# A change to a kernel

A Trainium2 kernel in raw Bass. Each change is traced through the code before it is run; then its result is given, and at the end why.

## The inputs

From the reference program:

~~~python
kernel_name = 'mk_conv_preact_d4_conv_nhwc256_r2_0079f7'
~~~

The reference program's inputs, by name, type and shape:

~~~text
x: float32 [4, 96, 96, 128]
L0_conv_W_qkv: float32 [128, 384]
L0_conv_b_qkv: float32 [384]
L0_conv_W_proj: float32 [128, 128]
L0_conv_b_proj: float32 [128]
L1_conv_w: float32 [3, 3, 4, 128]
L1_conv_b: float32 [128]
L1_conv_gamma: float32 [128]
L1_conv_beta: float32 [128]
L2_conv_w1: float32 [1, 1, 128, 32]
L2_conv_b1: float32 [1, 1, 1, 32]
L2_conv_w2: float32 [3, 3, 128, 32]
L2_conv_b2: float32 [1, 1, 1, 32]
L2_conv_w3: float32 [1, 1, 128, 1]
L2_conv_b3: float32 [1, 1, 1, 1]
L3_conv_w1: float32 [1, 1, 128, 32]
L3_conv_b1: float32 [1, 1, 1, 32]
L3_conv_w2: float32 [3, 3, 128, 32]
L3_conv_b2: float32 [1, 1, 1, 32]
L3_conv_w3: float32 [1, 1, 128, 1]
L3_conv_b3: float32 [1, 1, 1, 1]
~~~

## The kernel

This version passes the check below. Parts that the changes do not touch are left out, as marked.

~~~python
from contextlib import ExitStack
import numpy as np
import concourse.bass as bass
from concourse import mybir
F32 = mybir.dt.float32
F32R = mybir.dt.float32r
ALU = mybir.AluOpType
ACT = mybir.ActivationFunctionType
AX = mybir.AxisListType
P = 128
SIDE = 96
IMG = SIDE * SIDE
BANK = 512
HEADS, HD, WIN = 8, 16, 64
QUAD = 4 * WIN
ROW_STEPS = SIDE // 16
STEPS = ROW_STEPS * ROW_STEPS
ROLL = 4
FAR = 3.0e38
TR = 4
TILE = TR * SIDE
# ... lines 22 to 37 stand in the diff
    inv = (1.0 / 10000.0 ** (np.arange(4, dtype=np.float32) / 4)).astype(np.float32)
    c = np.arange(P)
    d = c % HD
    n = np.arange(WIN)
    pos = np.where((d < 8)[:, None], (n // 8)[None], (n % 8)[None]).astype(np.float32)
# ... lines 43 to 50 left out
def wait(eng, sem, n):
    if not isinstance(n, int) or n > 0:
        eng.wait_ge(sem, n)
class Chain:
    def __init__(self, eng, sem):
        self.eng, self.sem, self.n = eng, sem, 0
    def __call__(self, ins):
        self.n += 1
        ins.then_inc(self.sem, 1)
        self.eng.wait_ge(self.sem, self.n)
class Shared:
    def __init__(self, nc, ctx, images):
        self.nc, self.ctx, self.images = nc, ctx, images
# ... lines 64 to 70 stand in the diff
        self.bank = [self.psum[:, i, :] for i in range(8)]
    def sb(self, ctx, name, shape, dt=F32):
        return ctx.enter_context(self.nc.sbuf_tensor(name, shape, dt))
    def sem(self, name):
        self.sems.append(self.nc.alloc_semaphore(name=name))
        return self.sems[-1]
# ... lines 77 to 82 left out
def split_product(nc, out, w_hi, w_lo, x_hi, x_lo, start=True, stop=True):
    nc.tensor.matmul(out, w_hi, x_hi, start=start, stop=False)
    nc.tensor.matmul(out, w_hi, x_lo, start=False, stop=False)
    return nc.tensor.matmul(out, w_lo, x_hi, start=False, stop=stop)
def as_f32(ap):
    return ap.bitcast(F32)
LOAD_T = 8
LOAD_RING = 3
CHUNKS = 2 * LOAD_RING
def load_stage(sh, x_dram, const_dram):
    nc = sh.nc
    rounds = sh.tokens // (LOAD_RING * LOAD_T * P)
    with ExitStack() as ctx:
        raw = sh.sb(ctx, "load_raw", [P, LOAD_RING, LOAD_T, P])
        const_in = sh.sem("load_const_in")
        raw_in = [sh.sem(f"load_raw_in{i}") for i in range(LOAD_RING)]
        turned, kept, counted = sh.sem("load_turned"), sh.sem("load_kept"), sh.sem("load_counted")
# ... lines 100 to 102 left out
        def _(sp):
            sp.dma_start(sh.const[:, :], const_dram).then_inc(const_in, 16)
# ... lines 105 to 149 left out
def group_norm_stage(sh, tag, chunks, centre_only=False):
    nc, B = sh.nc, sh.images
    with ExitStack() as ctx:
        agg = sh.sb(ctx, f"{tag}_agg", [P, B, 2])
        t1, t2, t3 = (sh.sb(ctx, f"{tag}_t{i}", [P, B]) for i in range(3))
        chain, asked, rooted = sh.sem(f"{tag}_chain"), sh.sem(f"{tag}_asked"), sh.sem(f"{tag}_rooted")
        averaged, to_average = sh.sem(f"{tag}_averaged"), sh.sem(f"{tag}_to_average")
        mean_ps, var_ps = sh.bank[0][:, 0:B], sh.bank[1][:, 0:B]
# ... lines 158 to 160 left out
        def _(pe):
            pe.wait_ge(to_average, 1)
            nc.tensor.matmul(mean_ps, gavg, t3[:, :], start=True, stop=True).then_inc(averaged, 1)
            pe.wait_ge(to_average, 2)
            nc.tensor.matmul(var_ps, gavg, t2[:, :], start=True, stop=True).then_inc(averaged, 1)
        @block.scalar
        def _(act):
            act.wait_ge(asked, 1)
            nc.scalar.activation(t2[:, :], t1[:, :], ACT.Sqrt).then_inc(rooted, 1)
        @block.vector
        def _(dve):
# ... lines 172 to 174 left out
            nc.vector.tensor_copy(t3[:, :], agg[:, :, 0]).then_inc(to_average, 1)
            dve.wait_ge(averaged, 1)
# ... lines 177 to 179 left out
            nc.vector.tensor_tensor(t2[:, :], t1[:, :], agg[:, :, 1], ALU.add).then_inc(to_average, 1)
            dve.wait_ge(averaged, 2)
            def act_sqrt(out, v):
                dve.sem_inc(asked, 1)
                dve.wait_ge(rooted, 1)
# ... lines 185 to 190 left out
class BlockRow:
# ... lines 192 to 198 left out
    def ahead(self, j, images):
        n = (self.number * ROW_STEPS + j + 3) % (images * STEPS)
        return n // STEPS, n * QUAD
    def tile_before(self, i):
# ... lines 203 to 209 stand in the diff
        tables = sh.sb(ctx, "at_tables", [P, T_END])
        bias = sh.sb(ctx, "at_bias", [P, 6])
        b_out = sh.sb(ctx, "at_b_out", [P, 1])
        w_v, w_p = w[:, 4 * P:5 * P], w[:, 5 * P:6 * P]
# ... lines 214 to 221 left out
        top = [sh.sb(ctx, f"at_top{p}", [P, HEADS]) for p in range(2)]
        total = [sh.sb(ctx, f"at_total{p}", [P, HEADS]) for p in range(2)]
        inv = [[sh.sb(ctx, f"at_inv{i}{p}", [P, HEADS]) for p in range(2)] for i in range(2)]
        o_buf = [sh.sb(ctx, f"at_o{i}", [P, 16 * SIDE]) for i in range(2)]
        ps_q, ps_k, ps_s, ps_t, ps_p = sh.bank[0], sh.bank[1], sh.psum[:, 3:5, :], sh.bank[5:7], sh.bank[7]
        ps_v, ps_o = sh.bank[2][:, 0:QUAD], sh.bank[2][:, QUAD:2 * QUAD]
        s = {n: sh.sem(f"at_{n}") for n in (
            "w_in", "bv_done", "b_out", "zeroed", "xn", "v", "k",
# ... lines 230 to 236 stand in the diff
            prologue()
            for b in range(B):
                for r in range(ROW_STEPS):
                    row = BlockRow(b, r)
                    for j in range(ROW_STEPS):
# ... lines 242 to 245 left out
        def _(sp):
            sp.dma_start(w[:, :], w_dram).then_inc(s["w_in"], 16)
            sp.dma_start(bias[:, :], b_dram).then_inc(s["w_in"], 16)
            sp.dma_start(tables[:, :], tables_dram).then_inc(s["w_in"], 16)
            sp.wait_ge(s["zeroed"], 5)
            def spread(q, i):
# ... lines 252 to 255 left out
                    sp.dma_start(k_bd[i][HD * h:HD * (h + 1), h % (HEADS // 2), :],
                                 k_r[i][HD * h:HD * (h + 1), :]).then_inc(kbd_in[i], 16)
            def prologue():
                spread(0, 0)
# ... lines 260 to 272 stand in the diff
        def _(pool):
            for i in range(3):
                pool.memset(v_bd[i][:, :, :, :], 0.0).then_inc(s["zeroed"], 1)
            for i in range(2):
                pool.memset(k_bd[i][:, :, :], 0.0).then_inc(s["zeroed"], 1)
            def rotate_k(q, i):
# ... lines 279 to 281 left out
                nc.gpsimd.tensor_tensor(k_r[i][:, :], turn[2][:, :], turn[3][:, :],
                                        ALU.add).then_inc(s["k_r"], 1)
            def rotate_q(q, i):
                pool.wait_ge(s["q_kept"], q + 1)
                for m, at in ((0, T_CQ), (1, T_SQ)):
                    grid = turn[m][:, :].rearrange("p (w n) -> p w n", w=4)
# ... lines 288 to 293 left out
                nc.gpsimd.tensor_tensor(q_r[i][:, :], turn[0][:, :], turn[1][:, :],
                                        ALU.add).then_inc(s["q_r"], 1)
# ... lines 296 to 299 left out
            def step(n, j, row):
                i = j % 2
                rotate_k(n + 2, i)
                for p in range(2):
                    pool.wait_ge(s["inv"], 2 * n + p + 1)
                    nc.gpsimd.tensor_tensor(
                        prob[i][p][:, :, :], prob[i][p][:, :, :],
                        inv[i][p][:, :].unsqueeze(2).broadcast_to([P, HEADS, WIN]),
                        ALU.mult).then_inc(s["normed"], 1)
# ... lines 309 to 311 left out
        def _(act):
            act.wait_ge(s["w_in"], 48)
            act.wait_ge(s["zeroed"], 3)
            act.sem_inc(s["copied"], 2)
            act.sem_inc(s["o_buf"], 1)
            def normalise_x(q, i, image, col):
                wait(act, s["qk"], q - 1)
                wait(act, s["v"], q - 1)
                nc.scalar.activation(xn[i][:, :], sh.x[:, bass.ds(col, QUAD)], ACT.Identity,
                                     scale=sh.gscale[:, bass.ds(image, 1)],
                                     bias=sh.gshift[:, bass.ds(image, 1)]).then_inc(s["xn"], 1)
            def keep_v(q, k):
# ... lines 324 to 326 left out
                for half in range(2):
                    rows = slice(WIN * half, WIN * (half + 1))
# ... lines 329 to 339 left out
            def keep_o(n, half, j):
# ... lines 341 to 344 left out
                for e in range(2):
                    src = ps_o[:, 2 * WIN * e:2 * WIN * (e + 1)].rearrange("p (f i j) -> p i j f", f=2, j=8)
# ... lines 347 to 386 left out
        def _(dve):
# ... lines 388 to 390 left out
            dve.sem_inc(s["added"], 1)
# ... lines 392 to 402 left out
            def step(n, j, row):
                i = j % 2
                dve.wait_ge(s["scores"], n + 1)
                for p in range(2):
                    src = ps_s[:, :, QUAD * p:QUAD * (p + 1)].rearrange("p b (h m) -> p b h m", m=WIN)
# ... lines 408 to 410 left out
                    if row.masked:
                        table = tables[:, T_LIM:T_LIM + WIN].unsqueeze(1).unsqueeze(1).broadcast_to(split)
                        nc.vector.tensor_tensor(out, src, table, ALU.min).then_inc(s["limited"], 1)
                        src = out
# ... lines 415 to 446 left out
        def _(pe):
# ... lines 448 to 453 left out
            def project_in(q, i):
# ... lines 455 to 457 left out
                for m in (2, 3, 0, 1):
                    out = (ps_q, ps_k)[m // 2][:, m % 2 * QUAD:(m % 2 + 1) * QUAD]
                    for half in range(2):
                        part = slice(P // 2 * half, P // 2 * (half + 1))
# ... lines 462 to 477 left out
            def score(n, i):
# ... lines 479 to 481 left out
                for wdw in range(4):
                    p = wdw // 2
                    rows = slice(WIN * (wdw % 2), WIN * (wdw % 2 + 1))
# ... lines 485 to 517 left out
            def project(row, i):
                pe.wait_ge(s["o_buf"], row.number * ROW_STEPS + 1)
                pe.wait_ge(s["added"], row.number * 4 - 3 + i)
# ... lines 521 to 532 left out
            def tail(row):
                n = B * STEPS - 1
                turn_probs(n, 1)
                weigh(n, 2)
# ... lines 537 to 790 stand in the diff
            act.wait_ge(s["asked"], 1)
# ... lines 792 to 806 stand in the diff
            link(nc.vector.tensor_tensor(mean[:, :], mean[:, :], both[:, :, 0], ALU.subtract))
            link(nc.vector.tensor_tensor(mean[:, :], mean[:, :], mean[:, :], ALU.mult))
            link(nc.vector.tensor_tensor(both[:, :, 1], mean[:, :], agg[:, :, 1], ALU.add))
            dve.wait_ge(s["averaged"], 2)
            link(nc.vector.tensor_copy(total[:, :], total_ps))
            def act_sqrt(out, v):
                dve.sem_inc(s["asked"], 1)
                dve.wait_ge(s["rooted"], 1)
            rsqrt_steps(nc, link, act_sqrt, scale[:, :], total[:, 1:2], t1[:, :], t2[:, :], 1e-5)
            dve.wait_ge(s["gb_in"], 16)
            link(nc.vector.tensor_tensor(scale[:, :], scale[:, :], gb[:, 0:1], ALU.mult))
            link(nc.vector.tensor_tensor(t1[:, :], total[:, 0:1], scale[:, :], ALU.mult))
            nc.vector.tensor_tensor(shift[:, :], gb[:, 1:2], t1[:, :], ALU.subtract).then_inc(s["ready"], 1)
# ... lines 820 to 829 stand in the diff
                                           sh.x[:, t * TILE:(t + 1) * TILE]).then_inc(s["counted"], 1)
W_1, W_1B, W_B1, W_B2, W_3R, W_3C, W_B3, W_SMALL = 0, 32, 160, 161, 162, 290, 291, 292
W_E, W_D, W_END = W_SMALL, W_SMALL + 9 * 32, W_SMALL + 9 * 32 + 9 * P
STRIP_T = 4
STRIP = STRIP_T * TILE
STRIP_ROWS = STRIP_T * TR
IMG_STRIPS = TILES // STRIP_T
BLOCKS = 4
Z_BANKS = 5
X_RING = 9
A_RING = 3
GROUP_RING = 3 * STRIP_T
OLD_RING = (2, 3, 4)
R_RING = (5, 3, 3, 2)
ROWS_RING = 2
# ... lines 845 to 847 left out
def block_rows(i):
    return slice(32 * i, 32 * (i + 1))
def stack_stage(sh, tag, w_dram, x_dram, out_dram=None):
    nc = sh.nc
    strips = sh.images * IMG_STRIPS
    tiles = strips * STRIP_T
    with ExitStack() as ctx:
        def sb(name, shape, dt=F32):
            return sh.sb(ctx, f"{tag}_{name}", shape, dt)
        m1_b = sb("m1_b", [P, sh.images, P])
        m3 = sb("m3", [P, P])
        taps = sb("taps", [P, W_END - W_SMALL])
# ... lines 860 to 863 left out
        s = {n: sh.sem(f"{tag}_{n}") for n in (
            "w_in", "taps_in", "chain", "pe_chain", "grids_zeroed", "a_zeroed", "s1", "a",
            "top", "bottom", "z", "f", "x_scaled", "updated", "counted")}
        conv, delta, lower, upper, shifted, old_kept = (
            [sh.sem(f"{tag}_{n}{i}") for i in range(3)] for n in (
                "conv", "delta", "lower", "upper", "shifted", "old_kept"))
        relu = [sh.sem(f"{tag}_relu{q}") for q in range(BLOCKS)]
        x_in = [sh.sem(f"{tag}_x_in{i}") for i in range(3)]
        x_out = [sh.sem(f"{tag}_x_out{i}") for i in range(2)]
        rows_in = [[sh.sem(f"{tag}_rows{q}_in{i}") for i in range(2)] for q in range(BLOCKS)]
        if out_dram is not None:
            s.update({n: sh.sem(f"{tag}_{n}") for n in ("out_turned", "out_kept")})
        with ExitStack() as prep:
# ... lines 877 to 879 left out
            c1, c3 = sh.sb(prep, f"{tag}_c1", [P, 1]), sh.sb(prep, f"{tag}_c3", [P, 1])
# ... lines 881 to 883 left out
            def _(sp):
                sp.dma_start(w[:, :], w_dram[:, 0:W_SMALL]).then_inc(s["w_in"], 16)
                sp.dma_start(taps[:, :], w_dram[:, W_SMALL:W_END]).then_inc(s["taps_in"], 16)
# ... lines 887 to 904 left out
            def _(dve):
# ... lines 906 to 910 left out
                for i in range(3):
                    dve.wait_ge(s["pe_chain"], 2 + i)
                    link(nc.vector.tensor_tensor(dm[:, i + 1, :], dm[:, i, :], sh.bank[1 + i][0:32, 0:P + 1], ALU.add))
                    own = slice(32 * i, 32 * (i + 1))
# ... lines 915 to 944 left out
        above, below = ([sb(f"{n}{i}", [P, GROUP_RING, PITCH]) for i in range(3)] for n in ("above", "below"))
        r = [sb(f"r{q}", [P, R_RING[q], TILE]) for q in range(BLOCKS)]
        rows = sb("rows", [P, ROWS_RING, STRIP_ROWS, SIDE])
        ps_z, ps_a, ps_f, ps_out = sh.bank[0:Z_BANKS], sh.bank[5][:, 0:TILE], sh.bank[6][:, 0:TILE], sh.bank[7][:, 0:TILE]
        result = sh.stats[:, 0:TILE]
        inner = slice(1, 1 + SIDE)
        def grid(ap):
            return ap.rearrange("p (g c) -> p g c", c=SIDE)
        def acc(k):
            return ps_z[k % Z_BANKS][:, 0:TILE]
# ... lines 955 to 958 left out
        def image(k):
            return slice(k // IMG_STRIPS, k // IMG_STRIPS + 1)
        def x_tile(t):
            return x[:, t // STRIP_T % X_RING, t % STRIP_T * TILE:(t % STRIP_T + 1) * TILE]
# ... lines 963 to 981 left out
            def load(k):
                if has(k):
                    if k >= X_RING:
                        sp.wait_ge(x_out[(k - X_RING) % 2], 16 * ((k - X_RING) // 2 + 1))
                    wait(sp, s["s1"], STRIP_T * (k - 3) + 1)
                    sp.dma_start(x[:, k % X_RING, :], x_dram[:, k * STRIP:(k + 1) * STRIP]).then_inc(x_in[k % 3], 16)
# ... lines 988 to 1045 left out
        def _(act):
# ... lines 1047 to 1059 left out
            def keep_r(k, q):
                if has(k):
# ... lines 1062 to 1068 left out
                    nc.scalar.activation(r[q][:, k % R_RING[q], :], acc(k), ACT.Relu,
                                         bias=b2[:, 0:1]).then_inc(relu[q], 1)
            def spread(k, i):
# ... lines 1072 to 1080 left out
                if final(k):
                    to = STRIP_T * (k + 1) % GROUP_RING
# ... lines 1083 to 1176 left out
        def _(pe):
            pe.wait_ge(s["taps_in"], 16)
            def dense(k, part):
                if not has(k):
                    return
                if part == 0:
                    pe.wait_ge(s["a"], STRIP_T * (k + 1))
                    if k >= Z_BANKS:
                        pe.wait_ge(relu[3], k - Z_BANKS + 1)
                if part == 1:
                    pe.wait_ge(s["top"], k + 1)
# ... lines 1188 to 1197 left out
            def fold(k, i):
                if not has(k):
                    return
                pe.wait_ge(upper[i], k + 1)
# ... lines 1202 to 1209 stand in the diff
            def mix(at):
                u = at - TURN_LAG - 1
                if out_dram is not None and has_tile(u):
                    pe.wait_ge(s["updated"], u + 1)
                    wait(pe, s["out_kept"], u)
                    for q in range(TILE // P):
                        last = nc.tensor.transpose(ps_out[:, q * P:(q + 1) * P], result[:, q * P:(q + 1) * P],
                                                   sh.const[:, C_ID:C_ID + P])
                    last.then_inc(s["out_turned"], 1)
                t = at + TILE_LEAD
                if has_tile(t):
                    k = t // STRIP_T
# ... lines 1222 to 1229 stand in the diff
                    if i == 0:
# ... lines 1231 to 1238 stand in the diff
                fold(k - 2, 0)
                mix(at)
                dense(k, 1)
                mix(at + 1)
                fold(k - 3, 1)
                mix(at + 2)
                dense(k, 2)
                fold(k - 4, 2)
                mix(at + 3)
def program(nc, x, const, at_w, at_b, at_tables, c1_w, c1_b, bn, w2, w3, out):
# ... lines 1249 to 1265 stand in the diff
        stack_stage(sh, "l2", w2, x_mid)
# ... lines 1267 to 1281 stand in the diff
    d = np.zeros((4, 32, 3, 3, 4, 32), np.float32)
    for c in range(4):
        row = (0, 1, 2, -1) if c < 2 else (4, 1, 2, 3)
        for block in range(4):
# ... lines 1286 to 1300 left out
def kernel(**inputs):
# ... lines 1302 to 1304 left out
    images = x.shape[0]
# ... lines 1306 to 1311 left out
    b = [bq[:P], bq[:P][partner], bq[P:2 * P], bq[P:2 * P][partner], bq[2 * P:],
         np.asarray(inputs["L0_conv_b_proj"])]
    arrays = {
        "x": x.reshape(-1, P),
        "const": constants(images),
# ... lines 1317 to 1324 stand in the diff
    }
    arrays = {f"in_{k}": np.ascontiguousarray(v) for k, v in arrays.items()}
    nc = bacc.Bacc("TRN2", target_bir_lowering=False, num_devices=1, dynamic_dma_scratch_size=1024)
    args = [nc.dram_tensor(k, v.shape, F32, kind="ExternalInput").ap() for k, v in arrays.items()]
# ... lines 1329 to 1332 left out
~~~

## The check

Each version is built for the chip and then run in the instruction-level simulator with its race detector on. The run must end, and the outputs must be finite and agree with the reference within bounds. A version can fail by a data race, a semaphore race, a deadlock, NaN or inf, wrong values, a read of memory that it has not written, or a refusal by the build. The simulator fills memory that was never written with NaN and refuses most reads of bytes that still belong to an earlier tile.

## Change 1, to the kernel above

~~~diff
--- before.py
+++ after.py
@@ -22,16 +22,16 @@
 TILES = IMG // TILE
 PITCH = SIDE + 2
 C_ID, C_GAVG = 0, 128
-C_SAME, C_OWN, C_END = 256, 352, 592
+C_SAME, C_OWN, C_END = 256, 384, 608
 T_CQ, T_SQ, T_CK, T_SK, T_LIM, T_END = 0, 64, 128, 192, 256, 320
 def constants(images):
     c = np.arange(P)
     out = np.zeros((P, C_END), np.float32)
     out[:, C_ID:C_ID + P] = np.eye(P)
     out[:, C_GAVG:C_GAVG + P] = (c[:, None] // 4 == c[None] // 4) * 0.25
-    rows, own = np.arange(OUT_P), np.arange(2 * P - CB)
-    out[:OUT_P, C_SAME:C_SAME + OUT_P] = (rows[:, None] % CB == rows[None] % CB) / np.float32(FIT)
-    out[:OUT_P, C_OWN:C_END] = (rows[:, None] % CB == own[None] - (P - CB)) / np.float32(FIT)
+    own = np.arange(2 * P - QUARTER)
+    out[:, C_SAME:C_SAME + P] = (c[:, None] % QUARTER == c[None] % QUARTER) / np.float32(4)
+    out[:, C_OWN:C_END] = (c[:, None] % QUARTER == own[None] - (P - QUARTER)) / np.float32(4)
     return out
 def attention_tables():
     out = np.zeros((P, T_END), np.float32)
@@ -64,7 +64,7 @@
         self.tokens = images * IMG
         self.sems = []
         self.const = self.sb(ctx, "const", [P, C_END])
-        self.stats = self.sb(ctx, "stats", [P, max(images * BLOCKS_C * 24, TILE)])
+        self.stats = self.sb(ctx, "stats", [P, max(images * TILES * 6, TILE)])
         self.gscale = self.sb(ctx, "gscale", [P, images])
         self.gshift = self.sb(ctx, "gshift", [P, images])
         self.psum = ctx.enter_context(nc.psum_tensor("banks", [P, 8, BANK], F32))
@@ -203,7 +203,7 @@
         if self.r == 0:
             return (self.b - 1) * TILES + ((ROW_STEPS - 1) * 4 + 1 + i) % TILES
         return self.b * TILES + (self.r - 1) * 4 + 1 + i
-def attention_stage(sh, w_dram, b_dram, tables_dram, x_rows):
+def attention_stage(sh, w_dram, b_dram, tables_dram):
     nc, B = sh.nc, sh.images
     with ExitStack() as ctx:
         w = sh.sb(ctx, "at_w", [P, 6 * P])
@@ -230,7 +230,7 @@
             "qk", "k_turned", "q_kept", "q_turned",
             "q_r", "k_r", "v_bd", "scores", "limited", "top", "shifted", "exped", "summed", "inv",
             "normed", "turned", "copied", "pv", "o_buf", "projected", "added",
-            "counted", "gathered")}
+            "counted")}
         kbd_in = [sh.sem(f"at_kbd_in{i}") for i in range(2)]
         last_step = B * STEPS + 2
         def all_steps(eng, prologue, step, tail):
@@ -260,13 +260,7 @@
                 spread(1, 1)
             def step(n, j, row):
                 spread(n + 2, j % 2)
-                at = row.r * ROW_STEPS + j - ROW_STEPS
-                if row.b and at >= 0 and at % 2 == 0 and at // 2 < ROW_COPIES:
-                    sp.wait_ge(s["added"], TILES * row.b + 1)
-                    to, source = row_copy(sh, x_rows, row.b - 1, at // 2)
-                    sp.dma_start(to, source).then_inc(s["gathered"], 16)
             all_steps(sp, prologue, step, lambda row: None)
-            sp.wait_ge(s["gathered"], 16 * ROW_COPIES * (B - 1))
             sp.wait_ge(kbd_in[0], 128 * (last_step // 2))
             sp.wait_ge(kbd_in[1], 128 * (last_step // 2))
         @block.gpsimd
@@ -537,254 +531,165 @@
                 for i in range(4):
                     project(row, i)
             all_steps(pe, prologue, step, tail)
-FIT = 6
-SPAN = FIT + 2
-CB = 16
-BLOCKS_C = P // CB
-GROUPS = SIDE // FIT
-HALF = GROUPS // 2
-ROW_AT = (0, 1, 7, 2, 3, 4, 5, 6)
-OUT_P = FIT * CB
-C1_BANKS = 6
-C1_RING = 3
-ROW_COPIES = SPAN + 2
-def row_copy(sh, x_rows, b, n):
-    image = sh.x[:, b * IMG:(b + 1) * IMG].rearrange("p (r c) -> p r c", c=SIDE)
-    r = ROW_AT[n] if n < SPAN else (0, SPAN - 1)[n - SPAN]
-    g0, g1 = (1 if r == 0 else 0), (GROUPS - 1 if r == SPAN - 1 else GROUPS)
-    top = FIT * g0 - 1 + r
-    if n >= SPAN:
-        g0, g1, top = (0, 1, 0) if r == 0 else (GROUPS - 1, GROUPS, SIDE - 1)
-    return (x_rows[b, ROW_AT.index(r), :, g0:g1, :], image[:, top:top + FIT * (g1 - g0 - 1) + 1:FIT, :])
-def conv1_stage(sh, w_dram, b_dram, x_rows, y_dram):
+C1_T = 4
+C1_ROWS = C1_T * TR
+C1_SPAN = C1_T * TILE
+C1_GROUPS = IMG // C1_SPAN
+QUARTER = P // 4
+Y_RING = 3
+def conv1_stage(sh, w_dram, b_dram, y_dram):
     nc, B = sh.nc, sh.images
-    units = B * BLOCKS_C
-    halves, tiles = 2 * units, 4 * units
-    w_cols = BLOCKS_C * 3 * OUT_P
+    groups = B * C1_GROUPS
     with ExitStack() as ctx:
-        w_hi = sh.sb(ctx, "c1_w_hi", [P, BLOCKS_C, 3, OUT_P], F32R)
-        w_lo = sh.sb(ctx, "c1_w_lo", [P, BLOCKS_C, 3, OUT_P], F32R)
-        bias = sh.sb(ctx, "c1_bias", [OUT_P, BLOCKS_C])
-        scale, mean, minus = (sh.sb(ctx, f"c1_{n}", [P, BLOCKS_C * B]) for n in ("scale", "mean", "minus"))
-        pick = sh.sb(ctx, "c1_pick", [P, BLOCKS_C, SPAN, CB])
-        raw = sh.sb(ctx, "c1_raw", [P, 2, GROUPS, SIDE])
-        ring_hi = sh.sb(ctx, "c1_ring_hi", [P, C1_RING, HALF, PITCH], F32R)
-        ring_lo = sh.sb(ctx, "c1_ring_lo", [P, C1_RING, HALF, PITCH], F32R)
-        y = sh.sb(ctx, "c1_y", [P, 2, GROUPS, SIDE])
-        w = y[:, :, :, :].rearrange("p u g c -> p (u g c)")[:, 0:w_cols]\
-            .rearrange("p (b t m) -> p b t m", b=BLOCKS_C, t=3)
-        mean_ps, scale_ps = sh.bank[6][:, 0:BLOCKS_C * B], sh.bank[7][:, 0:BLOCKS_C * B]
+        w = sh.sb(ctx, "c1_w", [P, 3, 3, QUARTER])
+        bias = sh.sb(ctx, "c1_bias", [P, 4])
+        scale = sh.sb(ctx, "c1_scale", [P, 4 * B])
+        pick = sh.sb(ctx, "c1_pick", [P, 4, 4, QUARTER])
+        y = sh.sb(ctx, "c1_y", [P, Y_RING, 4, TILE])
+        scale_ps = sh.bank[7][:, 0:4 * B]
         s = {n: sh.sem(f"c1_{n}") for n in (
-            "w_in", "b_in", "gathered", "w_hi", "w_lo", "chain", "picked", "spread", "tables", "zeroed", "padded", "hi", "lo",
-            "conv", "y_kept", "counted")}
-        x_in, y_out = ([sh.sem(f"c1_{n}{i}") for i in range(2)] for n in ("x_in", "y_out"))
-        def where(u):
-            return u // BLOCKS_C, u % BLOCKS_C
-        def column(u):
-            b, cb = where(u)
-            return slice(cb * B + b, cb * B + b + 1)
+            "w_in", "b_in", "picked", "spread", "tables", "centred", "conv", "y_kept", "counted")}
+        y_out = [sh.sem(f"c1_y_out{i}") for i in range(Y_RING)]
+        def quarter(i):
+            return slice(QUARTER * i, QUARTER * (i + 1))
         block = ctx.enter_context(nc.Block())
         @block.sync
         def _(sp):
-            sp.dma_start(w, w_dram).then_inc(s["w_in"], 16)
+            sp.dma_start(w[:, :, :, :].rearrange("p a b m -> p (a b m)"), w_dram).then_inc(s["w_in"], 16)
             sp.dma_start(bias[:, :], b_dram).then_inc(s["b_in"], 16)
-            def load(u):
-                if u >= units:
-                    return
-                b, cb = where(u)
-                if u >= 2:
-                    sp.wait_ge(s["lo"], 2 * (u - 1))
-                if u == (B - 1) * BLOCKS_C:
-                    sp.wait_ge(s["gathered"], 16 * ROW_COPIES)
-                sp.dma_start(raw[:, u % 2, :, :].rearrange("p g c -> p (g c)"),
-                             x_rows[b, :, CB * cb:CB * (cb + 1)].rearrange("r c g x -> r c (g x)"))\
-                    .then_inc(x_in[u % 2], 16)
-            for u in range(3):
-                load(u)
-            for u in range(units):
-                load(u + 3)
-                if u < ROW_COPIES:
-                    to, source = row_copy(sh, x_rows, B - 1, u)
-                    sp.dma_start(to, source).then_inc(s["gathered"], 16)
-                b, cb = where(u)
-                sp.wait_ge(s["y_kept"], 4 * (u + 1))
-                sp.dma_start(y_dram[b, CB * cb:CB * (cb + 1)].rearrange("c i g x -> i c (g x)"),
-                             y[0:OUT_P, u % 2, :, :].rearrange("p g x -> p (g x)")).then_inc(y_out[u % 2], 16)
-            for i in range(2):
-                sp.wait_ge(y_out[i], 16 * (units // 2))
+            for g in range(groups):
+                for r in range(4):
+                    sp.wait_ge(s["y_kept"], 4 * g + r + 1)
+                    sp.dma_start(y_dram[quarter(r), g * C1_SPAN:(g + 1) * C1_SPAN].rearrange("j (c n) -> c j n", c=C1_T),
+                                 y[:, g % Y_RING, r, :]).then_inc(y_out[g % Y_RING], 16)
+            for i in range(Y_RING):
+                sp.wait_ge(y_out[i], 64 * ((groups - i + Y_RING - 1) // Y_RING))
         @block.gpsimd
         def _(pool):
-            nc.gpsimd.memset(as_f32(ring_hi[:, :, :, :]), 0.0)
-            nc.gpsimd.memset(as_f32(ring_lo[:, :, :, :]), 0.0).then_inc(s["zeroed"], 1)
-            pool.wait_ge(s["zeroed"], 1)
-            pool.wait_ge(s["tables"], 1)
-            for u in range(units):
-                pool.wait_ge(x_in[u % 2], 16 * (u // 2 + 1))
-                for n, (r, g) in enumerate(((0, 0), (SPAN - 1, GROUPS - 1))):
-                    part = slice(CB * ROW_AT.index(r), CB * (ROW_AT.index(r) + 1))
-                    wait(pool, s["padded"], 2 * u + n)
-                    nc.gpsimd.tensor_copy(raw[part, u % 2, g, :], mean[part, column(u)].broadcast_to([CB, SIDE]))\
-                        .then_inc(s["padded"], 1)
+            for g in range(groups):
+                b = g // C1_GROUPS
+                at = sh.x[:, g * C1_SPAN:(g + 1) * C1_SPAN]
+                nc.gpsimd.tensor_scalar(at, at, sh.gshift[:, b:b + 1], None, ALU.add).then_inc(s["centred"], 1)
         @block.scalar
         def _(act):
-            act.wait_ge(s["w_in"], 16)
-            for cb in range(BLOCKS_C):
-                nc.scalar.activation(w_hi[:, cb], w[:, cb], ACT.Copy).then_inc(s["w_hi"], 1)
-            act.wait_ge(s["zeroed"], 1)
             act.wait_ge(s["tables"], 1)
             act.wait_ge(s["b_in"], 16)
-            def hi(h):
-                if h >= halves:
-                    return
-                u = h // 2
-                if h % 2 == 0:
-                    act.wait_ge(x_in[u % 2], 16 * (u // 2 + 1))
-                    act.wait_ge(s["padded"], 2 * (u + 1))
-                wait(act, s["conv"], 2 * (h - C1_RING + 1))
-                nc.scalar.activation(ring_hi[:, h % C1_RING, :, 1:1 + SIDE],
-                                     raw[:, u % 2, h % 2 * HALF:(h % 2 + 1) * HALF, :], ACT.Identity,
-                                     bias=minus[:, column(u)]).then_inc(s["hi"], 1)
-            def keep_y(t):
-                u, g = t // 4, t % 4 * 4
-                act.wait_ge(s["conv"], t + 1)
-                if t % 4 == 0:
-                    act.wait_ge(s["w_lo"], BLOCKS_C)
-                    if u >= 2:
-                        act.wait_ge(y_out[u % 2], 16 * (u // 2))
-                        act.wait_ge(s["counted"], 4 * (u - 1))
-                b, cb = where(u)
-                nc.scalar.activation(y[0:OUT_P, u % 2, g:g + 4, :],
-                                     sh.bank[t % C1_BANKS][0:OUT_P, 0:TILE].rearrange("p (g c) -> p g c", c=SIDE),
-                                     ACT.Identity, scale=scale[0:OUT_P, column(u)],
-                                     bias=bias[:, cb:cb + 1]).then_inc(s["y_kept"], 1)
-            hi(0)
-            hi(1)
-            for h in range(halves):
-                hi(h + 2)
-                keep_y(2 * h)
-                keep_y(2 * h + 1)
+            for g in range(groups):
+                b = g // C1_GROUPS
+                if g >= Y_RING:
+                    act.wait_ge(y_out[g % Y_RING], 64 * (g // Y_RING))
+                    act.wait_ge(s["counted"], 4 * (g - Y_RING + 1))
+                for r in range(4):
+                    act.wait_ge(s["conv"], 4 * g + r + 1)
+                    nc.scalar.activation(y[:, g % Y_RING, r, :], sh.bank[4 * (g % 2) + r][:, 0:TILE], ACT.Identity,
+                                         scale=scale[:, r * B + b:r * B + b + 1], bias=bias[:, r:r + 1])\
+                        .then_inc(s["y_kept"], 1)
         @block.vector
         def _(dve):
-            link = Chain(dve, s["chain"])
             nc.vector.tensor_copy(
-                pick[:, :, :, :], sh.const[:, C_ID:C_ID + P].rearrange("p (b c) -> p b c", c=CB).unsqueeze(2)
-                .broadcast_to([P, BLOCKS_C, SPAN, CB])).then_inc(s["picked"], 1)
+                pick[:, :, :, :], sh.const[:, C_ID:C_ID + P].rearrange("p (r j) -> p r j", r=4).unsqueeze(2)
+                .broadcast_to([P, 4, 4, QUARTER])).then_inc(s["picked"], 1)
             dve.wait_ge(s["spread"], 1)
-            link(nc.vector.tensor_copy(minus[:, :], mean_ps))
-            link(nc.vector.tensor_scalar(mean[:, :], minus[:, :], -1.0, None, ALU.mult))
             nc.vector.tensor_copy(scale[:, :], scale_ps).then_inc(s["tables"], 1)
-            for cb in range(BLOCKS_C):
-                dve.wait_ge(s["w_hi"], cb + 1)
-                nc.vector.tensor_tensor(w_lo[:, cb], w[:, cb], as_f32(w_hi[:, cb]), ALU.subtract)\
-                    .then_inc(s["w_lo"], 1)
-            def lo(h):
-                if h >= halves:
-                    return
-                u = h // 2
-                dve.wait_ge(s["hi"], h + 1)
-                nc.vector.scalar_tensor_tensor(
-                    ring_lo[:, h % C1_RING, :, 1:1 + SIDE], raw[:, u % 2, h % 2 * HALF:(h % 2 + 1) * HALF, :],
-                    minus[:, column(u)], as_f32(ring_hi[:, h % C1_RING, :, 1:1 + SIDE]),
-                    ALU.add, ALU.subtract).then_inc(s["lo"], 1)
-            def count(t):
-                u, g = t // 4, t % 4 * 4
-                b, cb = where(u)
-                at = (cb * B + b) * 4 + t % 4
-                dve.wait_ge(s["y_kept"], t + 1)
-                nc.vector.bn_stats(sh.stats[0:OUT_P, at * 6:(at + 1) * 6],
-                                   y[0:OUT_P, u % 2, g:g + 4, :].rearrange("p g c -> p (g c)"))\
-                    .then_inc(s["counted"], 1)
-            lo(0)
-            lo(1)
-            for h in range(halves):
-                lo(h + 2)
-                count(2 * h)
-                count(2 * h + 1)
+            for g in range(groups):
+                for r in range(4):
+                    dve.wait_ge(s["y_kept"], 4 * g + r + 1)
+                    at = (r * groups + g) * 6
+                    nc.vector.bn_stats(sh.stats[:, at:at + 6], y[:, g % Y_RING, r, :]).then_inc(s["counted"], 1)
         @block.tensor
         def _(pe):
             pe.wait_ge(s["picked"], 1)
-            for out, src in ((mean_ps, sh.gshift), (scale_ps, sh.gscale)):
-                for cb in range(BLOCKS_C):
-                    last = nc.tensor.matmul(out[:, cb * B:(cb + 1) * B],
-                                            pick[:, cb].rearrange("p r c -> p (r c)"), src[:, 0:B],
-                                            start=True, stop=True)
+            for r in range(4):
+                last = nc.tensor.matmul(scale_ps[:, r * B:(r + 1) * B], pick[:, r].rearrange("p c j -> p (c j)"),
+                                        sh.gscale[:, 0:B], start=True, stop=True)
             last.then_inc(s["spread"], 1)
-            for t in range(tiles):
-                h, u = t // 2, t // 4
-                b, cb = where(u)
-                if b == 0:
-                    pe.wait_ge(s["w_lo"], cb + 1)
-                pe.wait_ge(s["hi"], h + 1)
-                pe.wait_ge(s["lo"], h + 1)
-                wait(pe, s["y_kept"], t - C1_BANKS + 1)
-                out = sh.bank[t % C1_BANKS][0:OUT_P, 0:TILE].rearrange("p (g c) -> p g c", c=SIDE)
-                for dx in range(3):
-                    at = (slice(None), h % C1_RING, slice(t % 2 * 4, t % 2 * 4 + 4), slice(dx, dx + SIDE))
-                    last = split_product(nc, out, w_hi[:, cb, dx, :], w_lo[:, cb, dx, :], ring_hi[at], ring_lo[at],
-                                         start=dx == 0, stop=dx == 2)
-                last.then_inc(s["conv"], 1)
-APPLY_G = GROUPS // 2
+            pe.wait_ge(s["w_in"], 16)
+            taps = [(0, 0)] + [(dy, dx) for dy in (0, -1, 1) for dx in (-1, 0, 1) if dy or dx]
+            for g in range(groups):
+                b, at = g // C1_GROUPS, g % C1_GROUPS
+                image = sh.x[:, b * IMG:(b + 1) * IMG].rearrange("p (r c) -> p r c", c=SIDE)
+                pe.wait_ge(s["centred"], g + 1 if at == C1_GROUPS - 1 else g + 2)
+                if g == 1:
+                    pe.wait_ge(s["tables"], 1)
+                if g >= 2:
+                    pe.wait_ge(s["y_kept"], 4 * (g - 1))
+                for n, (dy, dx) in enumerate(taps):
+                    c0, c1 = max(0, -dx), SIDE - max(0, dx)
+                    for r in range(4):
+                        for c in range(C1_T):
+                            top = C1_ROWS * at + TR * c
+                            r0, r1 = max(0, -dy - top), TR - max(0, top + TR + dy - SIDE)
+                            out = sh.bank[4 * (g % 2) + r][quarter(c), 0:TILE].rearrange("p (r c) -> p r c", c=SIDE)
+                            last = nc.tensor.matmul(
+                                out[:, r0:r1, c0:c1], w[quarter(r), dy + 1, dx + 1, :],
+                                image[quarter(r), top + r0 + dy:top + r1 + dy, c0 + dx:c1 + dx], start=n == 0,
+                                stop=n == len(taps) - 1, skip_group_check=True)
+                        if n == len(taps) - 1:
+                            last.then_inc(s["conv"], 1)
+APPLY_N = IMG // 2
+APPLY_PARTS = 6
 def batch_norm_stage(sh, gb_dram, y_dram, x_dram):
     nc, B = sh.nc, sh.images
     halves = 2 * B
-    chunks = FIT * halves
-    rows = APPLY_G * FIT
-    per_half = rows // TR
-    per_block = B * 4
+    chunks = APPLY_PARTS * halves
+    part = APPLY_N // APPLY_PARTS
+    per_half = APPLY_N // TILE
+    per_block = B * C1_GROUPS
     with ExitStack() as ctx:
         gb = sh.sb(ctx, "bn_gb", [P, 2])
-        agg = sh.sb(ctx, "bn_agg", [OUT_P, BLOCKS_C, 2])
-        mean, both = sh.sb(ctx, "bn_mean", [OUT_P, BLOCKS_C]), sh.sb(ctx, "bn_both", [OUT_P, BLOCKS_C, 2])
+        agg = sh.sb(ctx, "bn_agg", [P, 4, 2])
+        mean, both = sh.sb(ctx, "bn_mean", [P, 4]), sh.sb(ctx, "bn_both", [P, 4, 2])
         total = sh.sb(ctx, "bn_total", [P, 2])
         t1, t2, scale, shift = (sh.sb(ctx, f"bn_{n}", [P, 1]) for n in ("t1", "t2", "scale", "shift"))
-        y = sh.sb(ctx, "bn_y", [P, 3, FIT, APPLY_G, SIDE])
+        y = sh.sb(ctx, "bn_y", [P, 2, APPLY_N])
         s = {n: sh.sem(f"bn_{n}") for n in (
             "gb_in", "chain", "averaged", "asked", "rooted", "ready", "relu", "by_pool", "by_dve", "counted",
             "stored")}
-        y_in = [sh.sem(f"bn_y_in{i}") for i in range(3)]
-        mean_ps, total_ps = sh.bank[0][0:OUT_P, 0:BLOCKS_C], sh.bank[1][:, 0:2]
+        y_in = [sh.sem(f"bn_y_in{i}") for i in range(2)]
+        mean_ps, total_ps = sh.bank[0][:, 0:4], sh.bank[1][:, 0:2]
         block = ctx.enter_context(nc.Block())
         def by_pool(n):
             return n % 3 == 1
         def added(eng, m):
             eng.wait_ge(s["by_pool"], 2 * (m + 1))
             eng.wait_ge(s["by_dve"], 4 * (m + 1))
-        def rows_of(n):
-            m, i = n // FIT, n % FIT
-            return sh.x[:, m * rows * SIDE:(m + 1) * rows * SIDE]\
-                .rearrange("p (g i c) -> p g i c", i=FIT, c=SIDE)[:, :, i, :]
+        def x_of(n):
+            return sh.x[:, n * part:(n + 1) * part]
+        def y_of(n):
+            return y[:, n // APPLY_PARTS % 2, n % APPLY_PARTS * part:(n % APPLY_PARTS + 1) * part]
+        def minus_mean(n):
+            b = n // (2 * APPLY_PARTS)
+            return sh.gshift[:, b:b + 1]
         @block.sync
         def _(sp):
             sp.dma_start(gb[:, :], gb_dram).then_inc(s["gb_in"], 16)
             def load(m):
                 if m < halves:
-                    g = m % 2 * APPLY_G
-                    sp.dma_start(y[:, m % 3], y_dram[m // 2, :, :, g:g + APPLY_G, :]).then_inc(y_in[m % 3], 16)
-            for m in range(3):
+                    sp.dma_start(y[:, m % 2], y_dram[:, m * APPLY_N:(m + 1) * APPLY_N]).then_inc(y_in[m % 2], 16)
+            for m in range(2):
                 load(m)
             for m in range(halves):
                 added(sp, m)
-                at = slice(m * rows * SIDE, (m + 1) * rows * SIDE)
+                load(m + 2)
+                at = slice(m * APPLY_N, (m + 1) * APPLY_N)
                 sp.dma_start(x_dram[:, at], sh.x[:, at]).then_inc(s["stored"], 16)
-                load(m + 3)
             sp.wait_ge(s["stored"], 16 * halves)
         @block.tensor
         def _(pe):
-            pe.wait_ge(s["chain"], BLOCKS_C + 1)
-            nc.tensor.matmul(mean_ps, sh.const[0:OUT_P, C_SAME:C_SAME + OUT_P], mean[:, :], start=True,
+            pe.wait_ge(s["chain"], 5)
+            nc.tensor.matmul(mean_ps, sh.const[:, C_SAME:C_SAME + P], mean[:, :], start=True,
                              stop=True).then_inc(s["averaged"], 1)
-            pe.wait_ge(s["chain"], BLOCKS_C + 5)
-            for cb in range(BLOCKS_C):
-                at = C_OWN + P - CB - CB * cb
-                last = nc.tensor.matmul(total_ps, sh.const[0:OUT_P, at:at + P], both[:, cb, :],
-                                        start=cb == 0, stop=cb == BLOCKS_C - 1)
+            pe.wait_ge(s["chain"], 9)
+            for r in range(4):
+                at = C_OWN + P - QUARTER - QUARTER * r
+                last = nc.tensor.matmul(total_ps, sh.const[:, at:at + P], both[:, r, :], start=r == 0, stop=r == 3)
             last.then_inc(s["averaged"], 1)
         @block.gpsimd
         def _(pool):
             for n in range(chunks):
                 if by_pool(n):
                     pool.wait_ge(s["relu"], n + 1)
-                    nc.gpsimd.tensor_tensor(rows_of(n), rows_of(n), y[:, n // FIT % 3, n % FIT, :, :], ALU.add)\
+                    nc.gpsimd.scalar_tensor_tensor(x_of(n), y_of(n), minus_mean(n), x_of(n), ALU.subtract, ALU.add)\
                         .then_inc(s["by_pool"], 1)
         @block.scalar
         def _(act):
@@ -792,15 +697,15 @@
             nc.scalar.activation(t2[:, :], t1[:, :], ACT.Sqrt).then_inc(s["rooted"], 1)
             act.wait_ge(s["ready"], 1)
             for n in range(chunks):
-                m = n // FIT
-                act.wait_ge(y_in[m % 3], 16 * (m // 3 + 1))
-                yt = y[:, m % 3, n % FIT, :, :]
-                nc.scalar.activation(yt, yt, ACT.Relu, scale=scale[:, 0:1], bias=shift[:, 0:1]).then_inc(s["relu"], 1)
+                m = n // APPLY_PARTS
+                act.wait_ge(y_in[m % 2], 16 * (m // 2 + 1))
+                nc.scalar.activation(y_of(n), y_of(n), ACT.Relu, scale=scale[:, 0:1], bias=shift[:, 0:1])\
+                    .then_inc(s["relu"], 1)
         @block.vector
         def _(dve):
             link = Chain(dve, s["chain"])
-            for cb in range(BLOCKS_C):
-                link(nc.vector.bn_aggr(agg[:, cb, :], sh.stats[0:OUT_P, cb * per_block * 6:(cb + 1) * per_block * 6]))
+            for r in range(4):
+                link(nc.vector.bn_aggr(agg[:, r, :], sh.stats[:, r * per_block * 6:(r + 1) * per_block * 6]))
             link(nc.vector.tensor_copy(mean[:, :], agg[:, :, 0]))
             dve.wait_ge(s["averaged"], 1)
             link(nc.vector.tensor_copy(both[:, :, 0], mean_ps))
@@ -820,10 +725,10 @@
             for n in range(chunks):
                 if not by_pool(n):
                     dve.wait_ge(s["relu"], n + 1)
-                    nc.vector.tensor_tensor(rows_of(n), rows_of(n), y[:, n // FIT % 3, n % FIT, :, :], ALU.add)\
+                    nc.vector.scalar_tensor_tensor(x_of(n), y_of(n), minus_mean(n), x_of(n), ALU.subtract, ALU.add)\
                         .then_inc(s["by_dve"], 1)
-                if n % FIT == FIT - 1:
-                    m = n // FIT
+                if n % APPLY_PARTS == APPLY_PARTS - 1:
+                    m = n // APPLY_PARTS
                     added(dve, m)
                     for t in range(m * per_half, (m + 1) * per_half):
                         nc.vector.bn_stats(sh.stats[:, t * 6:(t + 1) * 6],
@@ -1202,8 +1107,8 @@
                 pe.wait_ge(shifted[i], k + 1 if final(k) else k + 2)
                 pe.wait_ge(relu[i], k + 1)
                 for dx in range(3):
-                    for part, of in ((slice(0, 64), above), (slice(64, 128), below)):
-                        last = nc.tensor.matmul(grid(acc(k)[part, :]), d[:, i, dx, part],
+                    for c, of in enumerate((above, above, below, below)):
+                        last = nc.tensor.matmul(grid(acc(k)[block_rows(c), :]), d[:, i, dx, block_rows(c)],
                                                 of[i][:, groups(k), dx:dx + SIDE], start=False, stop=dx == 2,
                                                 skip_group_check=True)
                 last.then_inc(conv[i], 1)
@@ -1222,8 +1127,10 @@
                     if t % STRIP_T == 0:
                         pe.wait_ge(x_in[k % 3], 16 * (k // 3 + 1))
                     wait(pe, s["a"], t)
-                    nc.tensor.matmul(ps_a, m1_b[:, t // TILES, :], x_tile(t), start=True, stop=True)\
-                        .then_inc(s["s1"], 1)
+                    for c in range(BLOCKS):
+                        last = nc.tensor.matmul(ps_a[block_rows(c), :], m1_b[:, t // TILES, block_rows(c)], x_tile(t),
+                                                start=True, stop=True)
+                    last.then_inc(s["s1"], 1)
                 u = at - TURN_LAG
                 if has_tile(u):
                     k, i = u // STRIP_T, u % STRIP_T * TR
@@ -1231,8 +1138,10 @@
                         for q in range(BLOCKS):
                             pe.wait_ge(rows_in[q][k % 2], 64 * (k // 2 + 1))
                     wait(pe, s["updated"], u)
-                    nc.tensor.matmul(grid(ps_f), m3[:, :], rows[:, k % ROWS_RING, i:i + TR, :], start=True,
-                                     stop=True).then_inc(s["f"], 1)
+                    for c in range(BLOCKS):
+                        last = nc.tensor.matmul(grid(ps_f[block_rows(c), :]), m3[:, block_rows(c)],
+                                                rows[:, k % ROWS_RING, i:i + TR, :], start=True, stop=True)
+                    last.then_inc(s["f"], 1)
             for k in steps:
                 at = STRIP_T * k
                 dense(k, 0)
@@ -1249,17 +1158,16 @@
     images = x.shape[0] // IMG
     with ExitStack() as ctx:
         sh = Shared(nc, ctx, images)
-        y = nc.dram_tensor("y", [images, P, FIT, GROUPS, SIDE], F32, kind="Internal").ap()
-        x_rows = nc.dram_tensor("x_rows", [images, SPAN, P, GROUPS, SIDE], F32, kind="Internal").ap()
+        y = nc.dram_tensor("y", [P, sh.tokens], F32, kind="Internal").ap()
         x_mid = nc.dram_tensor("x_mid", [P, sh.tokens], F32, kind="Internal").ap()
         with ExitStack() as resident:
             sh.x = sh.sb(resident, "x_res", [P, sh.tokens])
             load_stage(sh, x, const)
             group_norm_stage(sh, "gn0", IMG // BANK)
-            attention_stage(sh, at_w, at_b, at_tables, x_rows)
+            attention_stage(sh, at_w, at_b, at_tables)
             sh.recycle()
             group_norm_stage(sh, "gn1", TILES, centre_only=True)
-            conv1_stage(sh, c1_w, c1_b, x_rows, y)
+            conv1_stage(sh, c1_w, c1_b, y)
             batch_norm_stage(sh, bn, y, x_mid)
         sh.recycle()
         group_norm_stage(sh, "gn2", TILES)
@@ -1267,15 +1175,13 @@
         sh.recycle()
         group_norm_stage(sh, "gn3", TILES)
         stack_stage(sh, "l3", w3, x_mid, out)
-def row_taps(w):
-    w = np.asarray(w).reshape(3, 3, 4, BLOCKS_C, CB // 4, 4)
-    out = np.zeros((SPAN, CB // 4, 4, BLOCKS_C, 3, FIT, CB // 4, 4), np.float32)
-    for at, r in enumerate(ROW_AT):
-        for i in range(FIT):
-            if 0 <= r - i <= 2:
-                for group in range(CB // 4):
-                    out[at, group, :, :, :, i, group] = w[r - i, :, :, :, group].transpose(1, 2, 0, 3)
-    return out.reshape(P, BLOCKS_C, 3, OUT_P)
+def quarter_taps(w):
+    w = np.asarray(w).reshape(3, 3, 4, 4, QUARTER)
+    out = np.zeros((4, QUARTER, 3, 3, QUARTER), np.float32)
+    for j in range(QUARTER):
+        for o in range(j // 4 * 4, j // 4 * 4 + 4):
+            out[:, j, :, :, o] = w[:, :, j % 4, :, o].transpose(2, 0, 1)
+    return out.reshape(P, -1)
 def block_taps(w2):
     w2 = w2.reshape(3, 3, 4, 32, 32)
     e = w2.transpose(2, 3, 0, 1, 4).reshape(P, 9 * 32)
@@ -1317,8 +1223,8 @@
         "at_w": np.concatenate(w, 1),
         "at_b": np.stack(b, 1),
         "at_tables": attention_tables(),
-        "c1_w": row_taps(inputs["L1_conv_w"]),
-        "c1_b": np.tile(np.asarray(inputs["L1_conv_b"]).reshape(BLOCKS_C, CB).T, (FIT, 1)),
+        "c1_w": quarter_taps(inputs["L1_conv_w"]),
+        "c1_b": np.tile(np.asarray(inputs["L1_conv_b"]).reshape(4, QUARTER).T, (4, 1)),
         "bn": np.stack([np.asarray(inputs[f"L1_conv_{n}"]) for n in ("gamma", "beta")], 1),
         "w2": pack_stack(*(np.asarray(inputs[f"L2_conv_{n}"]) for n in ("w1", "b1", "w2", "b2", "w3", "b3"))),
         "w3": pack_stack(*(np.asarray(inputs[f"L3_conv_{n}"]) for n in ("w1", "b1", "w2", "b2", "w3", "b3"))),
~~~

### Trace

1. Hunks in order.
   - Constants: C_SAME/C_OWN/C_END become 256/384/608 with QUARTER matrices; `stats` becomes max(144·B, 384) columns.
   - Attention: the `x_rows` argument, the `gathered` semaphore, the sync copies and their wait go.
   - conv1: rewritten as direct tap matmuls on `sh.x`, with new `centred`, three `y_out` semaphores, and banks 0-7.
   - Batch norm: contiguous parts, a ring of 2, and `scalar_tensor_tensor` on DVE and Pool.
   - Stack: `fold`, `ps_a` and `ps_f` matmuls split into 32-column blocks.
   - `program`: the shape of `y` changes and `x_rows` is gone.
   - Host: `quarter_taps` and `c1_b`.

2. Constants. C_SAME is 128 wide, 256 to 384. `own` has 2·128−32 = 224 entries, and 608−384 = 224. The slice starts at C_OWN+96−32r. For r=3 it covers own 0..127, so row p hits output m with m−96 = p%32. For r=0 it covers own 96..223, which ends exactly at C_END. Output partition is 32r + p%32 each time. The averages divide by 4, the number of partitions sharing one channel. Closed.

3. Stats space. conv1's highest column is (3·6B + 6B−1)·6+6 = 144B. Batch norm and the later norms use 24 tiles·6 = 144B. gn0 uses 18 chunks, 108B. `result` needs 384 columns, which the max gives. Closed.

4. Attention removal. The removed wait on `added` guarded only the removed copies out of `sh.x`. `gathered` has no other printed user, and conv1 now reads `sh.x` directly. Nothing else leaned on it.

5. In-place centring. Pool runs `tensor_scalar(at, at, sh.gshift[:, b:b+1], None, ALU.add)` per group of 1536 columns, six groups per image. Could PE read rows not yet centred?
   - Group 0 covers rows 0..15 and its dy=1 taps read row 16, in group 1; PE waits for `centred` ≥ 2.
   - at=4 waits g+2, covering group 5.
   - at=5 stops at row 95 and waits g+1.
   - Rows above belong to earlier groups, already counted. The last wait is for all groups, so Pool has finished too.
   
   Each group is written once, before any reader. The old code added `minus`, built from gshift, so the sign agrees.

6. Tap bounds. For top=0, dy=−1: r0=1, so source rows are 0..2. For top=92, dy=1: r1 = 4−1 = 3, so source rows are 93..95. For dx=−1: outputs 1..95 read 0..94. There are 9 taps: one centre, two on its row, six others. Omitted edge products equal a zero pad of centred input, matching the old mean-filled rows and zero columns.

7. PSUM in conv1. Bank is 4·(g%2)+r, partitions 32c..32c+31. The centre tap has `start=True` and covers all 384 columns of the quadrant; later taps accumulate over subsets. The Trainium skill's PSUM page says first_mm clears the bank only in the quadrants written, so c=1 does not disturb c=0. The same page forbids different row tiles writing one bank together: row tile r owns its own bank here. Group 2 reuses banks 0-3 after `y_kept` ≥ 4, all of group 0; group 3 waits for 8. Bank 7 holds `scale_ps` until DVE copies it; its first reuse is g=1, r=3, after `tables` ≥ 1. ACT reads bank r after `conv` ≥ 4g+r+1, attached to the last c matmul, while PE goes on in bank r+1. The tensor engine page states that matmuls complete in program order. No overlap.

8. Operands. `w[quarter(r), ...]` and `image[quarter(r), ...]` both start at partition 32r with 32 rows, and outputs start at 32c; all are multiples of 32 and F32. `quarter_taps` gives out[r, j, dy, dx, o] only for o in j's group of four, with w[dy, dx, j%4, r, o]; the assigned shape is (4,3,3) on both sides. Flattened it is 128×288, the size of `w`. `pick` repeats identity columns 32r..32r+31 four times, so `scale` at 32c+j is channel 32r+j. Bias uses the same layout.

9. y ring of 3. ACT at g=3 waits y_out[0] ≥ 64, four DMAs of 16, and `counted` ≥ 4. At g=4 it waits y_out[1] ≥ 64 and `counted` ≥ 8. The shared semaphore is safe because group g+3's DMAs follow ACT's wait. With groups = 6B, each slot has 2B groups and the final wait is 128B. Source [128,384] and destination [4,32,384] have the same element order, c then j then n, and the channel/token target is right. The sync queue waits for every store, so `y` in DRAM is complete.

10. Batch norm counts. Four `bn_aggr` plus a copy give chain 5; four more links give 9, matching PE's waits of 5 and 9. Stats at (r·groups+g)·6 match the slices r·6B·6. Part is 768 and a half has six: n%3==1 gives 2 to Pool and 4 to DVE, matching `added`. The image index n//12 is right.

11. Could load(m+2) overwrite live y? It follows `added(sp, m)`, which means every consumer of slot m%2 finished, and those waited on ACT's in-place `relu`. y_in therefore has one load in flight per slot. Result: y − (−mean) + (x−mean) = y+x. DVE's `bn_stats` follows `added(dve, m)`. Operand order matches the passing DVE call. Is the Pool form legal? All operands are in SBUF; the Trainium skill does not list this instruction for Pool, so some build risk remains.

12. Space. bn_y falls from 55,296 to 36,864 bytes; conv1 loses the split rings and weights. Growth is absent elsewhere apart from 64 bytes of const.

13. Stack. `fold` uses above, above, below, below for quadrants 0..3, the same sources as the two 64-row halves, with the same K=128 and weight columns. `start=False` keeps accumulating per quadrant. `ps_a` and `ps_f` start each quadrant once and increment on the fourth matmul, so counts of `s1` and `f` are unchanged. The reader's waits still cover all four blocks.

14. Forecast. No fault follows. The riskiest access is PE reading the row below its group while Pool centres in place; `pe.wait_ge(s["centred"], ... g + 2)` closes it. Pool's new three-operand instruction is the residual doubt. A pass is expected.

Verdict before the run: it passes the check (chance of passing: 88 in 100).

### Result

The version was refused by the build.

~~~text
ValueError: I-24715: Engine Pool is invalid for TensorScalarPtr instruction. Must be DVE. A scalar_tensor_tensor runs only on the Vector engine (DVE), and the compiler refuses the program. Use nc.vector.scalar_tensor_tensor
  line 1236, in kernel: program(nc, *args)
  line 1171, in program: batch_norm_stage(sh, bn, y, x_mid)
  line 687, in batch_norm_stage: @block.gpsimd
  line 692, in _: nc.gpsimd.scalar_tensor_tensor(x_of(n), y_of(n), minus_mean(n), x_of(n), ALU.subtract, ALU.add)\
~~~

## Trying a fix

Step 11 left open whether Pool accepts this instruction; the build says no. The message names `scalar_tensor_tensor` in the `@block.gpsimd` body of `batch_norm_stage`, line 692, and allows it on DVE only. The change set this off by replacing Pool's `tensor_tensor` with one call that subtracts `minus_mean(n)` and adds `x_of(n)`, because `sh.x` now stays centred after conv1. A repair must give Pool's chunks the same y − gshift + x through instructions that Pool accepts. Pool's `tensor_scalar` was already accepted while conv1 was traced, and `tensor_tensor` served this place before. Two steps with a semaphore wait between them keep Pool's share and the counts in `added`; moving all chunks to DVE would discard that split. No other printed Pool line makes this call.

~~~diff
--- before.py
+++ after.py
@@ -645,5 +645,5 @@
         s = {n: sh.sem(f"bn_{n}") for n in (
             "gb_in", "chain", "averaged", "asked", "rooted", "ready", "relu", "by_pool", "by_dve", "counted",
-            "stored")}
+            "stored", "uncentred")}
         y_in = [sh.sem(f"bn_y_in{i}") for i in range(2)]
         mean_ps, total_ps = sh.bank[0][:, 0:4], sh.bank[1][:, 0:2]
@@ -689,7 +689,9 @@
             for n in range(chunks):
                 if by_pool(n):
+                    nc.gpsimd.tensor_scalar(x_of(n), x_of(n), minus_mean(n), None, ALU.subtract)\
+                        .then_inc(s["uncentred"], 1)
+                    pool.wait_ge(s["uncentred"], n // 3 + 1)
                     pool.wait_ge(s["relu"], n + 1)
-                    nc.gpsimd.scalar_tensor_tensor(x_of(n), y_of(n), minus_mean(n), x_of(n), ALU.subtract, ALU.add)\
-                        .then_inc(s["by_pool"], 1)
+                    nc.gpsimd.tensor_tensor(x_of(n), x_of(n), y_of(n), ALU.add).then_inc(s["by_pool"], 1)
         @block.scalar
         def _(act):
~~~

Pool now runs only forms already used on it. For n = 1, 4, 7 the count n // 3 + 1 is 1, 2, 3, so the add always follows its own subtraction. `by_pool` still rises twice per half. The semaphore adds one name where the change removed several. Rounding differs only by the order of additions. The main risk is a second fault in conv1 or the stack that the early refusal hid. Chance of passing: 84 in 100.

The patched version passed the check.

The run confirms that the build accepts Pool's `tensor_scalar` with `ALU.subtract` and the `tensor_tensor` add, and that the order and values hold in the simulator; the patched version was not run on a chip. The patch cures the fault and keeps Pool's share of the chunks. It gives up only the fused form on Pool, and adds an instruction and a wait per Pool chunk.

## Why change 1 failed

The deciding rule comes from the build's message: this fused instruction belongs to the Vector engine alone, wherever its operands lie. Before the change Pool's line in `batch_norm_stage` was a plain two-input add, because conv1 left `sh.x` uncentred and no mean had to be taken back out. Operands, shapes and semaphores play no part in the refusal.

On a chip. The build refuses this version, so no program exists and nothing reaches a chip.

The trace in hindsight. Step 11 went wrong. It reached the right call and asked "Is the Pool form legal?", then noted "All operands are in SBUF" and left the rest as build risk. SBUF placement settles the PSUM question only, not which engine accepts the instruction. "Operand order matches the passing DVE call" compares with a call on `nc.vector`, which says nothing of Pool. Step 14 then wrote "No fault follows" and ranked that doubt below the `centred` wait, which step 5 had closed.

The printed Pool code of the kernel before the change uses `memset`, `tensor_tensor` and `tensor_copy`; the kernel's one printed `scalar_tensor_tensor` is on `nc.vector`. The move of that form to a new engine was visible in the diff.

Step 12's "Growth is absent elsewhere apart from 64 bytes of const" holds only if "elsewhere" leaves out conv1: there `c1_y` grows from 12,288 to 18,432 bytes per partition, though conv1 as a whole shrinks.

To carry over. When a change puts an instruction such as `scalar_tensor_tensor` on Pool, check that the builder accepts that very instruction on Pool: a legal use on the Vector engine and operands in SBUF do not show it.
